# A change to a kernel

A Trainium2 kernel in Tile. Each change is traced through the code before it is run; then its result is given, and at the end why.

## The reference

~~~python
import numpy as np
import jax
import jax.numpy as jnp
def _softmax(x, axis=-1):
    return jax.nn.softmax(x, axis=axis)
def _gelu(x):
    return jax.nn.gelu(x, approximate=True)
def _silu(x):
    return jax.nn.silu(x)
def _sigmoid(x):
    return jax.nn.sigmoid(x)
def _layernorm(x, axis=-1, eps=1e-5):
    m = jnp.mean(x, axis=axis, keepdims=True)
    v = jnp.var(x, axis=axis, keepdims=True)
    return (x - m) / jnp.sqrt(v + eps)
def _scatter_add(tgt, idx, src, axis=0):
    return tgt.at[idx].add(src)
def _segment_sum(src, seg, n):
    return jax.ops.segment_sum(src, seg, n)
kernel_name = 'mk_conv_seq_d2_conv_nchw512_64207e'
def setup_inputs(seed: int = 0):
    np.random.seed(seed)
    _w = jnp.asarray
    def _rec_inputs():
        import jax
        import jax.numpy as jnp
        _gk = jax.random.key(seed)
        x = -0.0002928 + 1 * jax.random.normal(jax.random.fold_in(_gk, 1), (8, 512, 32, 32), jnp.float32)
        return x
    x = _rec_inputs()
    def _L0_conv_setup():
        import jax, jax.numpy as jnp
        import numpy as np
        GROUPS = 8
        N_HEADS = 8
        EPS = 1e-05
        key = jax.random.key(seed)
        ks = jax.random.split(key, 3)
        B, C, H, W = (8, 512, 32, 32)
        x = jax.random.normal(ks[0], (B, C, H, W), dtype=jnp.float32)
        qkv_w = jax.random.normal(ks[1], (3 * C, C), dtype=jnp.float32) * (1.0 / np.sqrt(C))
        proj_w = jax.random.normal(ks[2], (C, C), dtype=jnp.float32) * (1.0 / np.sqrt(C))
        return {'x': x, 'norm_gamma': jnp.ones((C,), jnp.float32), 'norm_beta': jnp.zeros((C,), jnp.float32), 'qkv_w': qkv_w, 'qkv_b': jnp.zeros((3 * C,), jnp.float32), 'proj_w': proj_w, 'proj_b': jnp.zeros((C,), jnp.float32)}
    _L0_conv_all = _L0_conv_setup()
    _L0_conv_in = {k: v for k, v in _L0_conv_all.items() if k in ('norm_gamma', 'norm_beta', 'qkv_w', 'qkv_b', 'proj_w', 'proj_b', )}
    del _L0_conv_all
    def _L1_conv_setup():
        import jax, jax.numpy as jnp
        import numpy as np
        EPS = 1e-05
        GROUPS = 8
        NUM_HEADS = 8
        def _group_norm(x, w, b):
            B, C, H, W = x.shape
            xg = x.reshape(B, GROUPS, -1)
            mean = xg.mean(axis=-1, keepdims=True)
            var = xg.var(axis=-1, keepdims=True)
            xn = ((xg - mean) * jax.lax.rsqrt(var + EPS)).reshape(B, C, H, W)
            return xn * w[None, :, None, None] + b[None, :, None, None]
        key = jax.random.key(seed)
        ks = jax.random.split(key, 6)
        C = 512
        s = 1.0 / np.sqrt(C)
        return {'x': jax.random.normal(ks[0], (8, C, 32, 32), dtype=jnp.float32), 'gn_w': jnp.ones((C,), jnp.float32), 'gn_b': jnp.zeros((C,), jnp.float32), 'wq': jax.random.normal(ks[1], (C, C), jnp.float32) * s, 'bq': jnp.zeros((C,), jnp.float32), 'wk': jax.random.normal(ks[2], (C, C), jnp.float32) * s, 'bk': jnp.zeros((C,), jnp.float32), 'wv': jax.random.normal(ks[3], (C, C), jnp.float32) * s, 'bv': jnp.zeros((C,), jnp.float32), 'wp': jax.random.normal(ks[4], (C, C), jnp.float32) * s, 'bp': jnp.zeros((C,), jnp.float32)}
    _L1_conv_all = _L1_conv_setup()
    _L1_conv_in = {k: v for k, v in _L1_conv_all.items() if k in ('gn_w', 'gn_b', 'wq', 'bq', 'wk', 'bk', 'wv', 'bv', 'wp', 'bp', )}
    del _L1_conv_all
    return {
        "x": x,
        "L0_conv_norm_gamma": _L0_conv_in["norm_gamma"],
        "L0_conv_norm_beta": _L0_conv_in["norm_beta"],
        "L0_conv_qkv_w": _L0_conv_in["qkv_w"],
        "L0_conv_qkv_b": _L0_conv_in["qkv_b"],
        "L0_conv_proj_w": _L0_conv_in["proj_w"],
        "L0_conv_proj_b": _L0_conv_in["proj_b"],
        "L1_conv_gn_w": _L1_conv_in["gn_w"],
        "L1_conv_gn_b": _L1_conv_in["gn_b"],
        "L1_conv_wq": _L1_conv_in["wq"],
        "L1_conv_bq": _L1_conv_in["bq"],
        "L1_conv_wk": _L1_conv_in["wk"],
        "L1_conv_bk": _L1_conv_in["bk"],
        "L1_conv_wv": _L1_conv_in["wv"],
        "L1_conv_bv": _L1_conv_in["bv"],
        "L1_conv_wp": _L1_conv_in["wp"],
        "L1_conv_bp": _L1_conv_in["bp"],
    }
def reference(x, L0_conv_norm_gamma, L0_conv_norm_beta, L0_conv_qkv_w, L0_conv_qkv_b, L0_conv_proj_w, L0_conv_proj_b, L1_conv_gn_w, L1_conv_gn_b, L1_conv_wq, L1_conv_bq, L1_conv_wk, L1_conv_bk, L1_conv_wv, L1_conv_bv, L1_conv_wp, L1_conv_bp):
    import jax
    import jax.numpy as jnp
    def _L0_conv_ref(x, norm_gamma, norm_beta, qkv_w, qkv_b, proj_w, proj_b):
        import jax, jax.numpy as jnp
        import numpy as np
        GROUPS = 8
        N_HEADS = 8
        EPS = 1e-05
        B, C, H, W = x.shape
        nh = N_HEADS
        hd = C // nh
        scale = hd ** (-0.5)
        S = H * W
        xg = x.reshape(B, GROUPS, -1)
        mean = xg.mean(axis=-1, keepdims=True)
        var = xg.var(axis=-1, keepdims=True)
        xn = ((xg - mean) * jax.lax.rsqrt(var + EPS)).reshape(B, C, H, W)
        xn = xn * norm_gamma[None, :, None, None] + norm_beta[None, :, None, None]
        qkv = jnp.einsum('oc,bchw->bohw', qkv_w, xn) + qkv_b[None, :, None, None]
        qkv = qkv.reshape(B, 3, nh, hd, S)
        q, k, v = (qkv[:, 0], qkv[:, 1], qkv[:, 2])
        attn = jax.nn.softmax(jnp.einsum('bhds,bhdt->bhst', q, k) * scale, axis=-1)
        out = jnp.einsum('bhst,bhdt->bhds', attn, v).reshape(B, C, H, W)
        return x + jnp.einsum('oc,bchw->bohw', proj_w, out) + proj_b[None, :, None, None]
    def _L1_conv_ref(x, gn_w, gn_b, wq, bq, wk, bk, wv, bv, wp, bp):
        import jax, jax.numpy as jnp
        import numpy as np
        EPS = 1e-05
        GROUPS = 8
        NUM_HEADS = 8
        def _group_norm(x, w, b):
            B, C, H, W = x.shape
            xg = x.reshape(B, GROUPS, -1)
            mean = xg.mean(axis=-1, keepdims=True)
            var = xg.var(axis=-1, keepdims=True)
            xn = ((xg - mean) * jax.lax.rsqrt(var + EPS)).reshape(B, C, H, W)
            return xn * w[None, :, None, None] + b[None, :, None, None]
        B, C, H, W = x.shape
        n_heads = NUM_HEADS
        d = C // n_heads
        scale = 1.0 / np.sqrt(d)
        x_flat = x.reshape(B, C, H * W).transpose(0, 2, 1)
        xn = _group_norm(x, gn_w, gn_b).reshape(B, C, H * W).transpose(0, 2, 1)
        q = (xn @ wq.T + bq).reshape(B, H * W, n_heads, d)
        k = (xn @ wk.T + bk).reshape(B, H * W, n_heads, d)
        v = (xn @ wv.T + bv).reshape(B, H * W, n_heads, d)
        attn = jnp.einsum('bnhd,bmhd->bhnm', q, k) * scale
        attn = jax.nn.softmax(attn, axis=-1)
        out = jnp.einsum('bhnm,bmhd->bnhd', attn, v).reshape(B, H * W, C)
        out = out @ wp.T + bp
        out = out + x_flat
        return out.transpose(0, 2, 1).reshape(B, C, H, W)
    def _gn(v, G=32, eps=1e-5):
        B_, C_, H_, W_ = v.shape
        g = v.reshape(B_, G, C_ // G, H_, W_)
        m = jnp.mean(g, axis=(2, 3, 4), keepdims=True)
        s = jnp.var(g, axis=(2, 3, 4), keepdims=True)
        return ((g - m) / jnp.sqrt(s + eps)).reshape(v.shape)
    def _ln_c(v, eps=1e-6):
        m = jnp.mean(v, axis=1, keepdims=True)
        s = jnp.var(v, axis=1, keepdims=True)
        return (v - m) / jnp.sqrt(s + eps)
    def _ln_t(v, eps=1e-5):
        m = jnp.mean(v, axis=-1, keepdims=True)
        s = jnp.var(v, axis=-1, keepdims=True)
        return (v - m) / jnp.sqrt(s + eps)
    def _to_tokens(v):
        B_, C_, H_, W_ = v.shape
        return v.reshape(B_, C_, H_ * W_).transpose(0, 2, 1)
    def _from_tokens(t, like):
        B_, C_, H_, W_ = like.shape
        return t.transpose(0, 2, 1).reshape(B_, C_, H_, W_)
    x = _L0_conv_ref(x, L0_conv_norm_gamma, L0_conv_norm_beta, L0_conv_qkv_w, L0_conv_qkv_b, L0_conv_proj_w, L0_conv_proj_b)
    x = _L1_conv_ref(x, L1_conv_gn_w, L1_conv_gn_b, L1_conv_wq, L1_conv_bq, L1_conv_wk, L1_conv_bk, L1_conv_wv, L1_conv_bv, L1_conv_wp, L1_conv_bp)
    return x
~~~

## The kernel

This version passes the check below. Parts that the changes do not touch are left out, as marked.

~~~python
from collections import deque
from contextlib import ExitStack
import concourse.bass as bass
import concourse.tile as tile
from concourse import mybir
from concourse._compat import with_exitstack
from concourse.masks import make_identity
F32 = mybir.dt.float32
BF16 = mybir.dt.bfloat16
I32 = mybir.dt.int32
AF = mybir.ActivationFunctionType
ALU = mybir.AluOpType
# ... lines 13 to 16 left out
P = 128
B, C, H, W = 8, 512, 32, 32
S = H * W
# ... lines 20 to 24 left out
NC = C // P
NT = S // P
HALF = S // 2
# ... lines 28 to 32 left out
RP = 32
NQ = P // RP
CH = C // 2
A11, S3, A12, A22, S1, S2, S4 = range(7)
NW = 7
K, V, Q, O = range(4)
FACTOR = {1: A11, 2: A12, 3: S4, 4: A22, 5: S1, 6: S2, 7: S3}
ORDER = (1, 5, 6, 2, 7, 3, 4)
# ... lines 41 to 48 stand in the diff
PLACE = {2: (0, 0), 6: (0, 1), 5: (1, 1), 7: (1, 0)}
DEEP_V = 3
ROUNDS = {0: ((O, 0), (K, 1)), 1: ((V, 1), (Q, 1)), 2: ((O, 1),), 3: ((V, 0),)}
OUTER_V = (1, 6, 7, 2, 3, 5, 4)
class Env:
    def vec(self, layer, which, cc):
        at = layer * NVEC + which + cc
# ... lines 56 to 71 left out
):
    nc = tc.nc
    xpool = ctx.enter_context(tc.tile_pool(name="xpool", bufs=2))
    acts = ctx.enter_context(tc.tile_pool(name="acts", bufs=1))
    epool = ctx.enter_context(tc.tile_pool(name="epool", bufs=PARTS + RING))
# ... lines 77 to 81 left out
    out_bias = acts.tile([P, 2, NC], F32, name="out_bias")
    out_step = acts.tile([P, 2, 2], F32, name="out_step")
    bias_step = acts.tile([P, 2, 2, 2], F32, name="bias_step")
    lmax = acts.tile([RP, 2, RP], F32, name="lmax")
    nc.gpsimd.memset(lmax, 1.0)
    rmax = acts.tile([RP, 2, RP], F32, name="rmax")
    nc.gpsimd.memset(rmax, 1.0)
    jobs = [(b0 + i, layer) for b0 in range(0, B, 2) for layer in range(2) for i in range(2)]
# ... lines 90 to 92 left out
    def later(delay, fn):
        todo.append((clock[0] + delay, fn))
    def advance(us):
        clock[0] += us
        due = sorted((t for t in todo if t[0] <= clock[0]), key=lambda t: t[0])
        for t in due:
            todo.remove(t)
            t[1]()
    def banks(half, use):
        if half in ps:
            ps.pop(half)[0].__exit__(None, None, None)
        turns[0] += 1
        guard = tc.tile_pool(
            name=f"ps{half}_{turns[0]}", bufs=2 if use == "two" else 1, space=PSUM,
            side=("left", "right")[half], reuse_waits="tile",
# ... lines 108 to 140 left out
    def fetch():
        if not plan or len(held) == RING:
            return
        key = plan.popleft()
        n, which, o = key
        layer = jobs[n][1]
        w = epool.tile([P, NW, P], F32, tag="e", name=f"w_{which}_{n}_{o}")
        held[key] = w
        if (which, layer, o) in deep and not (which == V and n < DEEP_V):
            nc.sync.dma_start(w, deep[which, layer, o])
        else:
            if o in BLOCK:
                src = raw_block(layer, which, *BLOCK[o])
            else:
                src = factors[which, layer][:, FACTOR[o]]
            nc.sync.dma_start(wide(w), src)
            if which != V:
                raw.add(key)
# ... lines 159 to 164 left out
        for part in range(4):
# ... lines 166 to 169 left out
    def deep_round(which, layer):
        box = []
        def start():
            t = acts.tile([P, NW, NW, P], F32, tag="deep", name=f"round_{which}_{layer}")
            box.append(t)
            for i in range(2):
                for j in range(2):
                    nc.sync.dma_start(
                        t[:, 2 * j + i, 0:4, :].rearrange("p (cc h) o -> p cc (h o)", cc=2),
                        raw_block(layer, which, i, j),
                    )
        def outer_(part):
            factor(box[0][:, :, 0:4, :], part)
        def store_outer():
            w = box[0][:, :, 0:4, :].rearrange("p f (c h) o -> p f c (h o)", c=2)
            store_factors(w, layer, which)
        def inner(part):
            factor(box[0].rearrange("p f a o -> p a f o"), part)
        def store(o):
            keep = wdram.tile([P, NW, P], F32, name=f"deep_{which}_{layer}_{o}")
            nc.sync.dma_start(keep, box[0][:, FACTOR[o]])
            deep[which, layer, o] = keep
        first = [lambda part=part: outer_(part) for part in range(4)]
        second = [lambda part=part: inner(part) for part in range(4)]
        return start, first, store_outer, second, [lambda o=o: store(o) for o in OUTER]
# ... lines 195 to 205 left out
    class Norm:
# ... lines 207 to 222 left out
        def sums(self, cc):
            nc.scalar.activation(
                xn[0][:, cc, :], xs[self.b][:, cc, :], AF.Identity, accum_out=self.mv[:, cc, 0:1]
            )
# ... lines 227 to 235 left out
        def sums_alone(self, cc):
            off, mv = self.off[:, cc : cc + 1], self.mv[:, cc, :]
            def first():
# ... lines 239 to 250 left out
        def groups(self):
# ... lines 252 to 263 left out
            for h in range(2):
                src = dg[h * NC : (h + 1) * NC].rearrange("c k -> (c k)").unsqueeze(0)
# ... lines 266 to 275 left out
        def apply(self, cc, cols=slice(0, S), scalar=True):
            to_, x, one = xn[0][:, cc, cols], xs[self.b][:, cc, cols], slice(cc, cc + 1)
# ... lines 278 to 281 left out
            else:
                nc.vector.tensor_scalar(
                    to_, x, self.mul[:, one], self.off[:, one], ALU.mult, ALU.add
                )
        def by_products(self, c, half, tag):
# ... lines 287 to 293 left out
            def deviation():
                pm = box.pop()
# ... lines 296 to 303 left out
            def power():
                nc.vector.tensor_scalar(dev, box.pop(), EPS, None, ALU.add)
# ... lines 306 to 312 left out
    def norm_steps(n):
        norm = Norm(n)
        def place():
            xn[0] = acts.tile([P, NC, S], F32, tag="xn", name=f"xn_{n}")
# ... lines 317 to 320 left out
        if n == 1:
            reads = [place] + [lambda cc=cc: norm.sums(cc) for cc in range(NC)]
# ... lines 323 to 325 left out
            return reads, [norm.groups, factors] + [lambda cc=cc: norm.apply(cc) for cc in range(NC)]
        reads = [lambda cc=cc, sh=sh: norm.stat(cc, sh) for cc in range(NC) for sh in range(2)]
        reads.append(norm.gather)
        steps = [norm.groups, factors] + [lambda cc=cc: norm.apply(cc) for cc in range(NC)]
        return reads, steps
    xn, tx, to = [None], [None], [None]
    qt, kt, vt = [None], [None], [None]
    def combine(src, t, part):
        b11, b12 = src[:, 0:2, :HALF], src[:, 0:2, HALF:]
        b21, b22 = src[:, 2:4, :HALF], src[:, 2:4, HALF:]
        if part == 0:
            nc.vector.tensor_sub(t[:, 0], b12, b11)
        elif part == 1:
            nc.vector.tensor_sub(t[:, 1], b22, t[:, 0])
        elif part == 2:
            nc.vector.tensor_sub(b12, b22, b12)
        else:
            nc.vector.tensor_sub(t[:, 2], b21, t[:, 1])
    def right(src, t, o):
        if o in (4, 5, 6):
            return t[:, {5: 0, 6: 1, 4: 2}[o]]
# ... lines 347 to 352 stand in the diff
            r = xn[0].rearrange("p (j a) (t b e) -> p j a t b e", a=2, t=2, b=2)
            def blk(a, b):
                return r[:, :, a, :, b, :]
            def at(c):
# ... lines 357 to 364 left out
        if part == 0:
            nc.vector.tensor_sub(at(0), blk(0, 1), blk(0, 0))
        elif part == 1:
            nc.vector.tensor_sub(at(1), blk(1, 1), at(0))
        elif part == 2:
# ... lines 370 to 372 left out
    def chain(product, put5, put, z, y, u, w):
        def step(o):
# ... lines 375 to 377 left out
            elif o == 5:
                put5(w)
            elif o == 6:
                nc.scalar.copy(u, z)
            elif o == 2:
                put(0, 0, y)
            elif o == 7:
                put(1, 1, z)
            elif o == 3:
                put(0, 1, u)
            else:
                put(1, 0, z)
        return step
    def half_phase(n, which, group, order):
        steps = []
        begins.clear()
        for i in range(2):
            by = {b: bank(i, b, f"{b}_{which}_{n}_{i}") for b in ("zyuv", "uvzy")[i]}
            product, put5, put, begin = group(i)
            steps.append(chain(product, put5, put, *(by[b] for b in "zyuv")))
# ... lines 398 to 400 left out
        for o in order:
            key = (n, which, o)
            turns = (1, 0) if o == order[-1] and n > 0 else (0, 1)
            def first(o=o, i=turns[0]):
                steps[i](o)
                advance(1.72)
            def second(o=o, key=key, i=turns[1]):
                steps[i](o)
# ... lines 409 to 411 left out
            thunks += [first, second]
        return thunks
    def v_phase(n, order, first=None):
        vt[0] = acts.tile([P, NT, C], F32, tag="v", name=f"v_{n}")
        dst, src = vt[0], xn[0]
        def group(i):
            s5 = epool.tile([P, 2, HALF], F32, tag="e", name=f"s5_{n}_{i}")[:, 0, :]
            begun = []
            def one(o, ps, ti, cc, start):
                w = first[:, FACTOR[o]] if first is not None else wide(held[n, V, o])
                t0 = (2 * i + ti) * P
                nc.tensor.matmul(
                    ps[:, ti * CH : (ti + 1) * CH],
                    right(src, tx[0], o)[:, cc, t0 : t0 + P], w[:, cc, :],
# ... lines 426 to 438 left out
            def put(oh, sh, ps):
                t0 = sh * NT // 2 + 2 * i
                to_ = dst[:, t0 : t0 + 2, oh * CH : (oh + 1) * CH]
                if sh == 0:
                    nc.scalar.copy(to_, tokens(ps))
                else:
                    nc.vector.tensor_add(to_, tokens(ps), tokens(s5))
            return product, lambda ps: nc.scalar.copy(s5, ps), put, begin
        return half_phase(n, V, group, order)
    def sums_of_four(r, slots):
        def blk(a, b):
            return r[:, a, b * QT : (b + 1) * QT]
        def first():
            nc.vector.tensor_sub(slots[0], blk(0, 1), blk(0, 0))
            nc.vector.tensor_sub(slots[1], blk(1, 1), slots[0])
        def second():
            nc.vector.tensor_sub(slots[2], blk(1, 1), blk(0, 1))
            nc.vector.tensor_sub(slots[3], blk(1, 0), slots[1])
        return first, second
    class OutputSums:
        def __init__(self, n):
            self.n, self.src, self.at = n, qt[0], {}
        def steps(self, c):
            def first():
                n = self.n
                if c == 2:
                    t = to[0][:, 3].rearrange("p a (b e) -> p (a b) e", b=2)
                    slots = [t[:, i, :] for i in range(4)]
                elif c == 3:
                    slots = []
                    for i in range(2):
                        t = apool.tile([P, HALF], F32, tag="px", name=f"os_{n}_{c}_{i}")
                        slots += [t[:, :QT], t[:, QT:]]
                else:
                    if c == 4:
                        t = apool.tile([P, 2, HALF], F32, tag="rb", name=f"os_{n}_{c}", bufs=1)
                    else:
                        t = apool.tile([P, 2, HALF], F32, tag="acc", name=f"os_{n}_{c}")
# ... lines 477 to 483 stand in the diff
        dst = {}
        with_v = n >= DEEP_V
        kinds = ((V,) if with_v else ()) + ((O,) if outs else ()) + (K, Q)
        chains = [(which, o) for which in kinds for o in (OUTER_V if which == V else OUTER)]
        base = len(OUTER) if with_v else 0
# ... lines 489 to 498 left out
        def p_tile(key, name, uses):
            while len(holds) >= PARTS:
                assert soonest or values or outer
# ... lines 502 to 506 left out
        def next_work(c, forced=False, limit=None):
# ... lines 508 to 514 left out
            if planned and planned[0][1] <= now and not forced:
                _, _, _, us, fn = planned.popleft()
            elif fits(shared):
                us, fn = shared.popleft()
            elif not shared and fits(soonest):
                us, fn = soonest.popleft()
            elif planned and planned[0][0] <= now and not forced:
                _, _, _, us, fn = planned.popleft()
            elif not shared and not soonest and fits(values):
                us, fn = values.popleft()
            elif outer:
                if outer[0] not in free and (room < ADD or ready.get(outer[0], 0.0) > start):
                    return False
                fn = outer.popleft()
                us = 0.0 if fn in free else ADD
            elif extra and extra[0][0] <= c - base and room > 0.65:
                us, fn = 0.65, extra.popleft()[1]
            else:
                return False
            fn()
            spend(us)
            return True
        def pump(c, limit):
# ... lines 538 to 549 stand in the diff
                (0.0, 28.5, 4, 0.7, c4[1]), (27.0, 30.5, 5, 0.75, c5[0]), (27.0, 31.5, 5, 0.7, c5[1]),
                (0.0, 33.0, 6, 1.14, combined[2]), (31.0, 34.5, 6, 0.75, c6[0]),
                (31.0, 35.5, 6, 0.7, c6[1]),
            ):
                planned.append((since, by, for_, us, fn))
        def job(which):
            return n - 1 if which == O else n
        fives, unread = {}, []
        def quarter(which, oh, sh):
            if which == V:
                return vt[0][:, 4 * sh : 4 * sh + 4, oh * CH : (oh + 1) * CH]
            return dst[which][:, 2 * oh : 2 * oh + 2, sh * HALF : (sh + 1) * HALF]
        def begin(c):
            which, o = chains[c]
            m = job(which)
            b, layer = jobs[m]
            if o == OUTER[0] and which in (K, Q):
                name = "k" if which == K else "q"
                dst[which] = acts.tile([P, NC, S], F32, tag=name, name=f"{name}_{n}")
# ... lines 569 to 572 left out
            if which == O and not with_v and c in (3, 4):
                soon.extend(outs.steps(c + 2))
            if which == O:
                while any(for_ <= c - base for _, _, for_, _, _ in planned):
                    planned.popleft()[-1]()
            if which == V and c == 1:
                vt[0] = acts.tile([P, NT, C], F32, tag="v", name=f"v_{n}")
            if which == O or o not in PLACE:
                uses = {1: 2, 6: 2, 5: 2, 7: 2}.get(o, 1) if which == O else 2 if o == 1 else 1
                e = p_tile((which, o), f"p_{n}_{c}", uses)
                if which == V:
# ... lines 584 to 590 left out
            fives[which, o] = s5
            half = (c + len(chains)) % 2
            ends = c + 1 == len(chains)
            names = "yvzu" if ends else ("vyuz", "zyuv")[(c // 2) % 2]
# ... lines 595 to 601 stand in the diff
                if o in (4, 5, 6):
                    d = deep_t[0][:, :, {5: 0, 6: 1, 4: 2}[o], :]
                else:
                    d = deep_x[0][:, :, {1: 0, 7: 1, 2: 2, 3: 3}[o], :]
                sums = [d[:, i, :] for i in range(4)]
            moving = {
                1: r[:, 0, :QT], 2: r[:, 1, :QT], 3: r[:, 1, QT:],
                5: sums[0], 6: sums[1], 7: sums[2], 4: sums[3],
            }
            lhs = held[m, which, o]
            def bias(oo):
# ... lines 613 to 615 left out
                if which == O:
# ... lines 617 to 623 left out
            def product(i, ps, start):
                if which == V:
# ... lines 626 to 636 left out
            def put(oo, ph, ps):
                if which == V:
                    nc.scalar.copy(
                        e[:, 2 * ph : 2 * ph + 2, oo * P : (oo + 1) * P],
                        ps.rearrange("p (t c) -> p t c", t=2),
                    )
                    return
                to_ = e[:, oo, ph * QT : (ph + 1) * QT]
                b = bias(oo)
                if ph == 0:
                    if b is None:
                        nc.scalar.copy(to_, ps)
                    else:
                        nc.scalar.activation(to_, ps, AF.Identity, bias=b)
                elif ends and oo == 1:
                    nc.scalar.activation(to_, ps, AF.Identity, bias=b)
                    nc.vector.tensor_add(to_, to_, s5)
                elif b is None:
                    nc.vector.tensor_add(to_, ps, s5)
                else:
                    nc.vector.scalar_tensor_tensor(to_, ps, b, s5, ALU.add, ALU.add)
            return chain(product, lambda ps: nc.scalar.copy(s5, ps), put, z, y, u, w)
        def end(c):
# ... lines 660 to 664 left out
            def add(to_, a, b, frees):
                def go():
                    nc.vector.tensor_add(to_, a, b)
                    let_go((which, frees))
                ready[go] = clock[0] + BEHIND
                outer.append(go)
            if which == V:
                def add_five():
                    unread.remove(c)
                    to_ = p(o)[:, 2:4, :].rearrange("p t (o c) -> p t o c", o=2)
                    five = fives[V, o].rearrange("p (t c) -> p t c", t=2).unsqueeze(2)
                    nc.vector.tensor_add(to_, to_, five.to_broadcast([P, 2, 2, P]))
                def plus(to_, a):
                    def go():
                        nc.vector.tensor_add(p(to_), p(to_), p(a))
                        let_go((V, a))
# ... lines 681 to 695 left out
            if which == O:
                b, layer = jobs[m]
                xt = xs[b]
                def more(oh, sh, part, moved=False):
                    cols = slice(sh * HALF, (sh + 1) * HALF)
                    to_ = xt[:, 2 * oh : 2 * oh + 2, cols]
                    def go():
                        if moved:
                            nc.gpsimd.dma_start(to_, p(part), accum_op=ALU.add)
                        else:
                            nc.vector.tensor_add(to_, to_, p(part))
                        let_go((which, part))
                        parts[oh, sh] -= 1
                        waiting[oh, sh] -= 1
                        if layer == 1 and parts[oh, sh] == 0:
                            rows = slice(oh * CH, (oh + 1) * CH)
                            later(8.0 if moved else 2.0, lambda: nc.sync.dma_start(
                                out[b, rows, cols].rearrange("(c p) s -> p c s", p=P), to_
                            ))
# ... lines 715 to 718 left out
                    elif waiting[oh, sh] == 1:
# ... lines 720 to 746 left out
        live, parts = {}, {(0, 0): 2, (0, 1): 3, (1, 1): 2, (1, 0): 2}
        waiting, free = dict.fromkeys(parts, 0), []
        soon, outer = deque(early), deque()
        def thunk(i, c, j):
            def go():
                if with_v and not began:
                    began.append(clock[0])
                    free_at[0] = clock[0] + TAIL
                if j == 0:
                    live[c] = begin(c)
                order = LAST_ORDER if c + 1 == len(chains) else ORDER
                live[c](order[j])
                if with_v:
                    if chains[c][0] != V and order[j] in (7, 3):
                        spend(0.38)
                    pump(c, limits[i] and clock[0] + limits[i])
                elif order[j] in (7, 3):
                    if soon:
                        soon.popleft()()
                    elif outer:
                        outer.popleft()()
                        while outer and outer[0] in free:
                            outer.popleft()()
                    elif extra and extra[0][0] <= c:
                        extra.popleft()[1]()
                if j == 6:
                    end(c)
                    if c + 1 == len(chains):
                        while outer:
                            outer.popleft()()
                        assert not shared and not soonest and not values and not planned
                advance(takes(c))
# ... lines 779 to 783 left out
        at = sorted((7 * c + 2 * j, c, j) for c in range(len(chains)) for j in range(7))
        at = [(c, j) for _, c, j in at]
# ... lines 786 to 810 left out
        at = slice(sh * QT, (sh + 1) * QT)
# ... lines 812 to 816 left out
    def last_sums(sh):
        def start():
            if sh == 0:
                tx[0] = acts.tile([P, 3, 2, HALF], F32, tag="t", name="t_last")
            nc.vector.tensor_sub(last_right(sh, 5), last_right(sh, 7), last_right(sh, 1))
        def second():
# ... lines 823 to 828 left out
    def last_proj(n, w, sh):
# ... lines 830 to 851 left out
        def put(oh, ph, ps):
            to_ = quarter(oh, ph)
            for a in range(2):
                oc = 2 * oh + a
                nc.vector.scalar_tensor_tensor(
                    to_[:, a], chunks(ps)[:, a], out_bias[:, layer, oc : oc + 1], to_[:, a],
                    ALU.add, ALU.add,
                )
                nc.sync.dma_start(
                    out[b, oc * P : (oc + 1) * P, sh * HALF + ph * QT : sh * HALF + (ph + 1) * QT],
                    to_[:, a],
                )
        step = chain(product, put5, put, z, y, u, w5)
# ... lines 865 to 867 left out
    class Attention:
        def __init__(self, n):
            self.n, self.q, self.k, self.v = n, qt[0], kt[0], vt[0]
            if n + 1 == len(jobs):
                self.groups = [(hp, sh) for sh in range(2) for hp in range(HP)]
            else:
                self.groups = [(hp, sh) for hp in range(HP) for sh in range(2)]
            self.steps = [(g, kc) for g in range(len(self.groups)) for kc in range(NT)]
            self.es, self.acc, self.po = {}, {}, {}
            self.summed, self.due = {}, {}
        def scores(self, i, tag="sc"):
            n, q, k = self.n, self.q, self.k
            groups, steps, es = self.groups, self.steps, self.es
            g, kc = steps[i]
            hp, sh = groups[g]
# ... lines 883 to 896 left out
        def add(self, i):
            g, kc = self.steps[i]
            first = 2 * self.pairs(g)
            if kc < first:
                return
            kc -= first
            acc, e = self.acc, self.es[i]
            if kc == 1:
                acc[g] = apool.tile([P, 2, HALF], F32, tag="acc", name=f"acc_{self.n}_{g}")
                nc.vector.tensor_add(acc[g], self.es[i - 1], e)
# ... lines 907 to 913 stand in the diff
            def add():
                nc.vector.tensor_add(self.acc[g], self.acc[g], self.summed.pop(i))
                if kc == 2 * self.pairs(g) - 1:
                    self.reduce(g)
            self.due[i + LEAD + LANDING] = add
        def values(self, i):
            n, v = self.n, self.v
            groups, steps, es, po = self.groups, self.steps, self.es, self.po
            g, kc = steps[i]
            hp, sh = groups[g]
            if kc == 0:
                po[g] = two_banks("po", f"po_{n}_{g}")
            e = es.pop(i)
            if kc < 2 * self.pairs(g):
                self.summed[i] = e
            for h in range(2):
                r = slice(h * HD, (h + 1) * HD)
                for j in range(2):
                    d0 = (2 * hp + j) * HD
                    nc.tensor.matmul(
                        po[g][j * HD : (j + 1) * HD, h, :], v[r, kc, d0 : d0 + HD], e[r, j, :],
                        start=(kc == 0), stop=(kc == NT - 1),
                    )
        def finish(self, g):
            self.take(g)
            if not self.pairs(g):
                self.reduce(g)
        def take(self, g, middle=None):
            n, q = self.n, self.q
            hp, sh = self.groups[g]
            to_ = q[:, hp, sh * HALF : (sh + 1) * HALF]
            p = self.po.pop(g)
            px = apool.tile([P, HALF], F32, tag="px", name=f"px_{n}_{g}")
            nc.scalar.copy(px, p[:, 0, :])
            if middle is None:
                nc.vector.tensor_add(to_, p[:, 1, :], px)
# ... lines 950 to 953 left out
            nc.vector.tensor_add(to_, py, px)
        def reduce(self, g):
            n, q, m = self.n, self.q, g % 2
            hp, sh = self.groups[g]
            if m == 0:
                self.r = small.tile([P, NQ, 2, RP], F32, tag="r", name=f"r_{n}_{g}", bufs=1)
            nc.vector.tensor_reduce(
                self.r[:, 0, m, :], self.acc.pop(g).rearrange("p j (b e) -> p (j b) e", e=RP), AX.X,
# ... lines 962 to 965 left out
            before = self.groups[g - 1]
# ... lines 967 to 970 left out
            r, first = self.r, slice(0, RP)
            ends = g + 1 == len(self.groups)
# ... lines 973 to 975 left out
            def gather():
                for i in range(1, NQ):
                    src, to_ = r[i * RP : (i + 1) * RP, 0], r[first, i]
                    if ends:
                        nc.vector.tensor_copy(to_, src)
                    else:
                        nc.sync.dma_start(to_, src)
            def invert():
                inv = ri[first].rearrange("p m j b -> p m (j b)")
                nc.vector.tensor_reduce(lt, r[first].rearrange("p a m b -> p m b a"), AX.X, ALU.add)
                nc.vector.reciprocal(inv, lt)
                box.append(apool.tile([P, 2, HALF], F32, tag="rb", name=f"rb_{n}_{g}", bufs=1))
                if ends:
                    for i in range(1, NQ):
                        nc.vector.tensor_copy(
                            ri[i * RP : (i + 1) * RP, :, 0, :], ri[first, :, i * RP // HD, :]
# ... lines 992 to 1005 left out
            def spread():
                if ends:
                    nc.vector.transpose(
                        box[0].rearrange("p m (b e) -> p m b e", e=RP),
                        ri[:, :, 0, :].unsqueeze(3).to_broadcast([P, 2, RP // 2, RP]),
                    )
            def normalise():
                nc.vector.tensor_mul(place, place, box[0])
            times = (0.0, 0.2, 7.6, 8.2) if ends else (0.0, 7.6, 7.7, 16.2)
            for at, step in zip(times, (gather, invert, spread, normalise)):
                later(at, step)
        def run(self, chores, moves, taken=False):
            steps = self.steps
            self.add(1)
            self.add(2)
            self.values(0)
            for at in (chores, moves):
                if 2 in at:
                    at[2]()
            for i in range(3, len(steps) + LEAD):
                if i < len(steps):
                    self.scores(i)
                self.values(i - LEAD)
                g, kc = steps[i - LEAD]
                if kc % 2 == 1 and kc < 2 * self.pairs(g):
                    self.add_pair(i - LEAD)
# ... lines 1032 to 1046 stand in the diff
        worst = small.tile([RP, 2, RP], F32, tag="rt", name="worst", bufs=1)[:, 0, :]
        nc.vector.tensor_copy(worst, lmax[:, 0, :])
        nc.vector.tensor_reduce(worst[:, 0:1], lmax[:, 0, :], AX.X, ALU.max)
        turned = small.tile([RP, 2, RP], F32, tag="lt", name="turned", bufs=1)[:, 0, :]
        nc.vector.transpose(turned, worst)
        top = small.tile([1, 1], F32, tag="top", name="top")
        nc.vector.tensor_reduce(top, turned[0:1, :], AX.X, ALU.max)
        nc.vector.tensor_scalar(env.sound, top, SUM_LIMIT, None, ALU.is_le)
    def sums(n):
        def start():
            tx[0] = acts.tile([P, 3, 2, HALF], F32, tag="t", name=f"t_{n}")
# ... lines 1058 to 1074 stand in the diff
        made = []
        def sums_(part, direct):
            if not made:
                made.append(True)
                d = acts.tile([P, 4, 7, QT], F32, tag="deep", name=f"deep_{n}")
                deep_x[0], deep_t[0] = d[:, :, :4, :], d[:, :, 4:, :]
            inner_sums(part, direct)
        return [
            lambda part=part, direct=direct: sums_(part, direct)
            for direct in (True, False) for part in range(4)
        ]
    def extend_plan(n):
        plan.extend((n, V, o) for o in (OUTER_V if n >= DEEP_V else ORDER))
        plan.extend((n - 1, O, o) for o in (OUTER if n >= DEEP_V else ORDER))
        plan.extend((n, which, o) for which in (K, Q) for o in OUTER)
    def make_out_bias(layer):
        rows, bvb = [], []
        def load():
# ... lines 1093 to 1114 left out
        return load, [lambda oc=oc: add_up(oc) for oc in range(NC)]
# ... lines 1116 to 1155 left out
    first = v_phase(0, (1, 5, 2, 6, 7, 3, 4), v0)
    quarter1, quarter2 = slice(0, QT), slice(QT, HALF)
    left, right_ = slice(0, HALF), slice(HALF, S)
# ... lines 1159 to 1164 left out
        for _ in range(2):
# ... lines 1166 to 1214 left out
    first[2]()
# ... lines 1216 to 1223 left out
    first[3]()
# ... lines 1225 to 1227 left out
    first[4]()
    combine(xn[0], tx[0], 1)
    factor(k0, 0)
    factor(v0, 2)
    first[5]()
    combine(xn[0], tx[0], 2)
    for part in (1, 2, 3):
        factor(k0, part)
    factor(v0, 3)
    combine(xn[0], tx[0], 3)
    store_factors(k0, 0, K)
    for layer in range(2):
        for i, which in enumerate((BK, BQ)):
# ... lines 1241 to 1245 left out
    def first_plan():
        plan.extend((0, which, o) for which in (K, Q) for o in OUTER)
        for _ in range(RING):
            fetch()
    for i, step in enumerate(deep_steps(0)):
        later(0.2 + 1.7 * i if i < 4 else 5.2 + 1.7 * i, step)
    later(5.0, first_plan)
    later(21.0, lambda: store_factors(v0, 0, V))
    for thunk in first[6:-1]:
        thunk()
    advance(0.0)
    rest = first[-1:]
    extra = deque((0, lambda part=part: factor(q0, part)) for part in range(4))
    extra.append((1, lambda: store_factors(q0, 0, Q)))
    load, bias_steps = make_out_bias(0)
    extra.append((6, load))
    extra.extend((9, fn) for fn in bias_steps)
    reads, steps = norm_steps(1)
    for n in range(-1, len(jobs)):
        last = n + 1 == len(jobs)
        outs = None
        if n >= 0:
            chores, moves = {}, {}
            def put(i, fn):
# ... lines 1270 to 1296 stand in the diff
                if n == 0:
                    for i, fn in zip((3, 3, 4, 5, 6, 8, 10, 11, 12, 13, 15), reads):
                        put(i, fn)
                    at = (22, 30, 34, 35, 37, 38, 41, 44, 47, 50)
                elif n >= DEEP_V:
                    for i, fn in enumerate(reads):
                        put(3 + i, fn)
# ... lines 1304 to 1311 stand in the diff
                        put(at, fn)
                else:
                    for at, fn in zip((57, 58, 59, 60), deep_first[4:]):
# ... lines 1315 to 1324 stand in the diff
                if jobs[n][1] == 1 and jobs[n][0] + 2 < B:
                    ahead.append((11, lambda b=jobs[n][0] + 2: (x_tile(b), load_x(b))))
                both, plan_sums = deep_phases(n + 1, ahead, outs)
                att.run(chores, moves, True)
# ... lines 1329 to 1331 left out
                if n + 2 < len(jobs):
                    reads, steps = norm_steps(n + 2)
                att.take(len(att.groups) - 1, both[0])
# ... lines 1335 to 1338 left out
                att = Attention(n + 1)
                att.scores(0)
                att.scores(1)
                banks(1, "two")
                att.scores(2, "po")
                continue
            att.run(chores, moves)
            banks(0, "one")
            banks(1, "one")
            if last:
                for i, fn in enumerate(last_sums(1)):
                    later(7.0 + 0.8 * i, fn)
# ... lines 1351 to 1354 left out
            outs = OutputSums(n)
            out_sums(n, outs)
            first = v_phase(n + 1, ORDER)
            for thunk in first[:-1]:
                thunk()
            rest = first[-1:]
            extra = deque()
            if jobs[n][1] == 1 and jobs[n][0] + 2 < B:
                extra.append((11, lambda b=jobs[n][0] + 2: (x_tile(b), load_x(b))))
            if n == 1:
                load, bias_steps = make_out_bias(1)
                extra.append((8, load))
                extra.extend((11, fn) for fn in bias_steps)
            if n + 2 < len(jobs):
                reads, steps = norm_steps(n + 2)
                if n + 2 <= DEEP_V:
                    extra.extend((15, fn) for fn in reads)
        both, _ = deep_phases(n + 1, extra, outs, deep_first[:4] if outs else ())
# ... lines 1373 to 1379 left out
        att = Attention(n + 1)
        att.scores(0)
        att.scores(1)
        banks(1, "two")
        att.scores(2, "po")
    for half in (1, 0):
        ps.pop(half)[0].__exit__(None, None, None)
# ... lines 1387 to 1390 left out
):
# ... lines 1392 to 1396 left out
    acts = ctx.enter_context(tc.tile_pool(name="gacts", bufs=1))
# ... lines 1398 to 1564 left out
def kernel(**inputs):
# ... lines 1566 to 1569 left out
    c0, c1 = "L0_conv_", "L1_conv_"
# ... lines 1571 to 1609 left out
~~~

## The check

Each version is built for the chip and then run in the instruction-level simulator with its race detector on. The run must end, and the outputs must be finite and agree with the reference within bounds. A version can fail by a data race, a semaphore race, a deadlock, NaN or inf, wrong values, a read of memory that it has not written, or a refusal by the build. The simulator fills memory that was never written with NaN and refuses most reads of bytes that still belong to an earlier tile. Tile gives a tile its slot at its first write; tiles of one tag take their slots in the order in which the code first writes them, while other ready work may be reordered; a deadlock over slots is found when the kernel is built.

## Change 1, to the kernel above

~~~diff
--- before.py
+++ after.py
@@ -41,8 +41,8 @@
 OUTER = (1, 2, 6, 5, 7, 3, 4)
 LAST_ORDER = (1, 5, 6, 7, 2, 3, 4)
 QT = HALF // 2
-RING = 6
-PARTS = 6
+RING = 5
+PARTS = 7
 LANDING = 5
 BLOCK = {1: (0, 0), 2: (0, 1), 4: (1, 1)}
 AHEAD, TAIL, SLACK, BEHIND, ADD = 0.8, 12.0, 0.6, 1.2, 1.24
@@ -347,6 +347,21 @@
         rows = 0 if o in (1, 7) else 2
         cols = slice(0, HALF) if o in (1, 2) else slice(HALF, S)
         return src[:, rows : rows + 2, cols]
+    def out_right(src, t, o):
+        b11, b12 = src[:, 0:2, :HALF], src[:, 0:2, HALF:]
+        b21, b22 = src[:, 2:4, :HALF], src[:, 2:4, HALF:]
+        return {1: b11, 5: b12, 2: b21, 3: b22}[o] if o in (1, 5, 2, 3) else t[:, {7: 0, 6: 1, 4: 2}[o]]
+    def out_combine(src, t, part):
+        b11, b12 = src[:, 0:2, :HALF], src[:, 0:2, HALF:]
+        b21, b22 = src[:, 2:4, :HALF], src[:, 2:4, HALF:]
+        if part == 0:
+            nc.vector.tensor_sub(b12, b12, b11)
+        elif part == 1:
+            nc.vector.tensor_sub(t[:, 1], b22, b12)
+        elif part == 2:
+            nc.vector.tensor_sub(t[:, 0], t[:, 1], b11)
+        else:
+            nc.vector.tensor_sub(t[:, 2], b21, t[:, 1])
     def inner_sums(part, direct):
         if direct:
             d = deep_x[0]
@@ -477,7 +492,7 @@
                     t = t.rearrange("p a (b e) -> p (a b) e", b=2)
                     slots = [t[:, i, :] for i in range(4)]
                 self.at[c] = slots
-                self.pair = sums_of_four(right(self.src, to[0], OUTER[c]), slots)
+                self.pair = sums_of_four(out_right(self.src, to[0], OUTER[c]), slots)
                 self.pair[0]()
             return [first, lambda: self.pair[1]()]
     def deep_phases(n, extra, outs=None, early=()):
@@ -538,12 +553,12 @@
             while free_at[0] < clock[0] + AHEAD and next_work(c, limit=limit):
                 pass
         def plan_sums():
-            start, combined = out_combines(n - 1, outs)
+            combined = out_combines(n - 1, outs)
             c0, c1, c2, c3, c4, c5, c6 = (outs.steps(c) for c in range(7))
             later(6.2, c0[0])
             later(6.9, c0[1])
             for since, by, for_, us, fn in (
-                (0.0, 13.5, 2, 1.14, start), (0.0, 15.0, 1, 0.75, c1[0]), (0.0, 16.0, 1, 0.7, c1[1]),
+                (0.0, 15.0, 1, 0.75, c1[0]), (0.0, 16.0, 1, 0.7, c1[1]),
                 (0.0, 17.5, 2, 1.14, combined[0]), (0.0, 19.0, 2, 0.75, c2[0]),
                 (0.0, 20.0, 2, 0.7, c2[1]), (0.0, 21.5, 3, 0.75, c3[0]), (0.0, 22.5, 3, 0.7, c3[1]),
                 (0.0, 25.5, 4, 1.14, combined[1]), (0.0, 27.5, 4, 0.75, c4[0]),
@@ -595,7 +610,7 @@
             taken = {b: bank(half, b, f"{b}d_{n}_{c}")[:, :QT] for b in sorted(names, key="yuvz".index)}
             z, y, u, w = (taken[b] for b in names)
             if which == O:
-                r = right(outs.src, to[0], o)
+                r = out_right(outs.src, to[0], o)
                 sums = outs.at[c - base]
             else:
                 r = right(xn[0], tx[0], o)
@@ -907,7 +922,10 @@
             elif kc > 1:
                 nc.vector.tensor_add(acc[g], acc[g], e)
         def pairs(self, g):
-            return 0 if g + 1 == len(self.groups) else 2
+            left = len(self.groups) - 1 - g
+            if left == 0 and self.n + 1 == len(jobs):
+                return 0
+            return 3 if self.n < 4 and left > 2 else 2
         def add_pair(self, i):
             g, kc = self.steps[i]
             nc.gpsimd.dma_start(self.summed[i], self.summed.pop(i - 1), accum_op=ALU.add)
@@ -1032,15 +1050,15 @@
                 if i in self.due:
                     self.due.pop(i)()
                 if kc == NT - 1:
-                    if taken and g + 1 == len(self.groups):
-                        self.reduce(g)
-                    else:
+                    if not taken or g + 1 < len(self.groups):
                         self.finish(g)
                     advance(0.85)
                 for at in (chores, moves):
                     if i in at:
                         at[i]()
                 advance(1.71)
+            for i in sorted(self.due):
+                self.due.pop(i)()
     def judge():
         nc.vector.tensor_max(lmax, lmax, rmax)
         nc.vector.tensor_max(lmax[:, 0, :], lmax[:, 0, :], lmax[:, 1, :])
@@ -1058,17 +1076,18 @@
             combine(xn[0], tx[0], 0)
         return [start] + [lambda part=part: combine(xn[0], tx[0], part) for part in (1, 2, 3)]
     def out_combines(n, outs):
-        def start():
-            to[0] = acts.tile([P, 4, 2, HALF], F32, tag="k", name=f"to_{n}")
-            combine(outs.src, to[0], 0)
         def part(i):
-            return lambda: combine(outs.src, to[0], i)
-        return start, [part(i) for i in (1, 2, 3)]
+            def go():
+                if i == 1:
+                    to[0] = acts.tile([P, 4, 2, HALF], F32, tag="k", name=f"to_{n}")
+                out_combine(outs.src, to[0], i)
+            return go
+        return [part(i) for i in (1, 2, 3)]
     def out_sums(n, outs):
-        start, parts = out_combines(n, outs)
+        parts = out_combines(n, outs)
         c0, c1, c2, c3, c4 = (outs.steps(c) for c in range(5))
-        steps = c0 + [start] + c3 + c1 + [parts[0]] + c2 + [parts[1]] + c4 + [parts[2]]
-        times = (0.1, 1.0, 2.5, 4.5, 5.5, 6.5, 7.5, 8.6, 14.0, 15.8, 16.5, 17.5, 19.2, 21.0)
+        steps = c0 + c3 + c1 + [parts[0]] + c2 + [parts[1]] + c4 + [parts[2]]
+        times = (0.1, 1.0, 4.5, 5.5, 6.5, 7.5, 8.6, 14.0, 15.8, 16.5, 17.5, 19.2, 21.0)
         for at, step in zip(times, steps):
             later(at, step)
     def deep_steps(n):
@@ -1270,27 +1289,31 @@
                 while i in chores:
                     i += 1
                 chores[i] = fn
+                return i
+            def put_rounds():
+                at = 2 if n < 2 else 9
+                for made in ROUNDS.get(n, ()):
+                    load, first, store_outer, second, stores = deep_round(*made)
+                    moves[at] = load
+                    at += 3
+                    for fn in first:
+                        at = put(at + 1, fn)
+                    if made in ((O, 1), (V, 1)):
+                        moves[at + 1] = store_outer
+                        at += 4
+                    for fn in second:
+                        at = put(at + 1, fn)
+                    for fn in stores:
+                        at += 2
+                        moves[at] = fn
+                    at += 2
             if last:
                 w = last_weights(n)
                 for i, fn in enumerate(last_sums(0)):
                     put(49 + 3 * i, fn)
             else:
-                at = 2 if n < 2 else 9
-                for made in ROUNDS.get(n, ()):
-                    load, first, store_outer, second, stores = deep_round(*made)
-                    moves[at] = load
-                    at += 4
-                    for i, fn in enumerate(first):
-                        put(at + i, fn)
-                    at += 4
-                    if made in ((O, 1), (V, 1)):
-                        moves[at] = store_outer
-                        at += 4
-                    for i, fn in enumerate(second):
-                        put(at + i, fn)
-                    for i, fn in enumerate(stores):
-                        moves[at + 4 + 2 * i] = fn
-                    at += 18
+                if n == 0:
+                    put_rounds()
                 for i, (_, fn) in enumerate(extra):
                     put(2 + i, fn)
                 at = (10, 19, 22, 24, 26, 28, 36, 39, 42, 45)
@@ -1304,8 +1327,13 @@
                     at = (18, 25, 26, 28, 30, 31, 33, 35, 37, 39)
                 elif n + 1 == DEEP_V:
                     at = (10, 19, 22, 24, 26, 28, 30, 32, 35, 38)
-                for i, fn in zip(at, steps + sums(n + 1)):
+                for i, fn in zip(at, steps):
                     put(i, fn)
+                if n > 0:
+                    put_rounds()
+                for i, fn in zip(at[len(steps) :], sums(n + 1)):
+                    put(i, fn)
+                put(48, lambda q=att.q: out_combine(q, None, 0))
                 deep_first = deep_steps(n + 1)
                 if n + 1 >= DEEP_V:
                     for at, fn in zip((41, 43, 45, 47, 49, 51, 53, 55), deep_first):
@@ -1315,10 +1343,11 @@
                         put(at, fn)
                 def begin_plan():
                     extend_plan(n + 1)
-                    for _ in range(RING):
-                        fetch()
-                put(61 if n + 1 < DEEP_V else 56, begin_plan)
-            assert max(chores, default=0) < NT * len(att.groups)
+                    fetch()
+                    fetch()
+                for at, fn in zip((57, 60, 62), (begin_plan, fetch, fetch)):
+                    put(at, fn)
+            assert max([*chores, *moves], default=0) < NT * len(att.groups)
             if n + 1 >= DEEP_V and not last:
                 outs = OutputSums(n)
                 ahead = deque()
~~~

### Trace

1. Hunks in order.
- Constants: `RING` 6→5, `PARTS` 6→7; `epool` has bufs `PARTS + RING`, 12 before and after.
- New `out_right`/`out_combine`: `b12` of the attention output is rewritten in place, and slots 0, 1, 2 of `to` hold the other combinations.
- `OutputSums.steps` and `begin` read through `out_right`.
- `plan_sums`: the `start` entry is dropped.
- `pairs`: 3 for early jobs with `left > 2`, 0 only for the last group of the last job, else 2.
- `run`: the last group is no longer reduced directly, and `self.due` is flushed after the loop.
- `out_combines`/`out_sums`: the `to` tile (tag "k") is made at part 1; 13 steps against 13 times.
- Driver: `put` returns its index, `put_rounds` spaces the rounds anew, `out_combine(q, None, 0)` goes to chore 48, and the fetches are spread out.

2. Algebra. Old: t0=b12−b11, t1=b22−t0, b12:=b22−b12, t2=b21−t1; factor 5 reads t0 and 7 reads b12. New: b12:=b12−b11, t1=b22−b12, t0=t1−b11, t2=b21−t1. Here t0 = b22−(b12−b11)−b11 = b22−b12, which is factor 7's value. `out_right` sends 5 to b12, and 7, 6, 4 to t0, t1, t2. `t=None` at part 0 is harmless, since only `b12` and `b11` are touched. The algebra closes.

3. Is b12 final at chore 48? It holds hp 0 and 1 with sh=1, so groups 1 and 3. `values(0)` precedes the loop, which starts at `range(3, ...)` with `self.values(i - LEAD)`, so LEAD is 2. Group 3 with three pairs has its last pair at step 29, handled at i=31 and due at 29+2+5=36. Its `normalise` comes 16.2 later. Nine advances of 1.71 plus the 0.85 at i=41 give 16.24, so it fires in the last advance of i=44. With two pairs it is earlier. Chore 48 is safe.

4. Three pairs: is `acc[g]` there when the first due add runs? `first` is 6, so acc is made at kc=7. The line calling `add` in the loop is left out; the printed `self.add(1)` and `self.add(2)` fit index i, hence loop trip 8g+7. The first pair (kc=1) is due at 8g+1+7=8g+8. That is one trip later, and the next group's acc starts no earlier than 8g+13, after the reduce at 8g+12. No conflict is shown.

5. Last group, n=0. `left` is 0 and `n + 1` is not `len(jobs)`, so `pairs` gives 2. The pairs are at steps 57 and 59, due at 64 and 66. The loop is `range(3, 66)`, so i=65 is the last trip and key 66 is met only by `for i in sorted(self.due)`. `sorted` makes a list, so popping is legal. By then `acc[7]` exists, made at step 61. `finish` skips `reduce`, because `pairs` is not zero. So `reduce(7)` runs once, but after the two advances of i=65 (0.85 and 1.71).

6. Who relied on the earlier time? `reduce` has `ends` true for g=7, with times `(0.0, 0.2, 7.6, 8.2)`. `normalise` does `tensor_mul(place, place, box[0])` on q 8.2 after the reduce. Before the change, `finish` reduced inside i=65 before 2.56 of advance, so at the return of `run` the multiply lay 8.2−2.56=5.64 ahead. Now it lies the full 8.2 ahead.

7. Readers for n=0, where `run` is followed by `banks` (no advance) and `out_sums(n, outs)`. Steps and times pair as c0 at 0.1 and 1.0, c3 at 4.5 and 5.5, c1 at 6.5 and 7.5, part 1 at 8.6, c2 at 14.0 and 15.8, and the rest from 16.5. c0 reads b11 and c3 reads b12, both finished. c1 is `OUTER[1]`=2, which `out_right` sends to b21 = `src[:, 2:4, :HALF]`, hp 2 and 3 with sh=0. Group 6 is (3, 0), so row a=1 of that block is group 6's output. `reduce` keeps m=0 and m=1 in one `r` and one `box`, so groups 6 and 7 are normalised together by the call at 8.2. Does anything put that multiply ahead of c1? `advance` sorts the due entries: 6.5 and 7.5 sort before 8.2 even when all are due in one call. Before the change 5.64 came before 6.5, so the order has flipped. Lines 1351 to 1354 stand between, after a body for `if last:`; no printed advance for n=0 is among them.

8. What do the early reads hold? `take` has written the raw sum of exp·v into q, without the softmax denominator. c1 then forms slots[0]=blk(0,1)−blk(0,0) from the finished row, slots[1]=blk(1,1)−slots[0], slots[2]=blk(1,1)−blk(0,1) and slots[3]=blk(1,0)−slots[1], with blk(1,·) larger by the denominator, a sum over 1024 keys. Are the slots rebuilt later? `self.at[c] = slots` is set once, and `begin` takes `sums = outs.at[c - base]` for c=1 with base 0. Moving operands 6, 7 and 4 come from the raw values, while 1, 2 and 3 are read from q after the multiply. The inner products no longer belong to one matrix. Tile orders accesses to the same bytes as they are written, so no race and no NaN follows: the read is legal and finite, with the wrong content.

9. n=1 takes the same path. For n≥2 the `taken` path plans c1 with `since` 0.0, but `free_at[0] = clock[0] + TAIL` sets 12.0 at the start, so the later multiply is less exposed. Part 1 at 8.6 still follows 8.2.

10. Rounds for n=1, default `at`. The first round loads at move 2, factors at chores 6–9, stores the outer at 10, factors at 14–17 and stores at 19..31. The second loads at 33, factors at 37–44 and stores at 46..58. The "deep" tile of n=2 is first written by chore 57, before the store at 58 is coded. Is that a cycle over the single slot? The store at 58 needs only the factors at 41–44 and is ready work, and nothing it needs depends on the new tile. The write waits for the release. No cycle appears. For n=0 the stores end at 54. The assert on moves (58 < 64) holds, barring leftover extras.

11. The tag "k" tile `to` is now first written at part 1, after attention n has ended and before `k_{n+1}` is first written in the K chains. c1, c3 and c0 do not touch `to`, and c2, which takes slot 3, follows part 1. `plan_sums` keeps combined[0] ahead of c2. This closes. The `epool` total is unchanged, and at the end of attention about six "e" tiles plus at most four fetched ones fit in 12.

12. Weighing. The combination algebra, chore 48, the tiles and the rounds hold as far as they are printed. The delayed `reduce(7)` moves `normalise` from 5.64 to 8.2 past the end of attention, while c1's reads stay at 6.5 and 7.5. That is fixed in the emitted order, so it is certain on every schedule for jobs 0 and 1. The output projection mixes unnormalised and normalised values. The forecast is a build that finishes and a run that ends with finite, wrong outputs.

Verdict before the run: it gives wrong values (chance of passing: 8 in 100).

### Result

The version gave wrong values.

~~~text
output 0 (8, 512, 32, 32): relative error 1.648e+01 (under 2e-2 is asked for); farthest at (1, 109, 10, 7): 760.0917358398438 for -0.8019430637359619
~~~

## Trying a fix

Trace step 7 found it: in `out_sums`, c1 at 6.5 and 7.5 reads group 6's row before `normalise` at 8.2. The relative error 1.648e+01, with 760.09 for -0.80, fits unnormalised sums. Both c1 times must follow 8.2; this keeps the late reduction and c2's 14.0.

~~~diff
--- before.py
+++ after.py
@@ -1088,5 +1088,5 @@
         c0, c1, c2, c3, c4 = (outs.steps(c) for c in range(5))
         steps = c0 + c3 + c1 + [parts[0]] + c2 + [parts[1]] + c4 + [parts[2]]
-        times = (0.1, 1.0, 4.5, 5.5, 6.5, 7.5, 8.6, 14.0, 15.8, 16.5, 17.5, 19.2, 21.0)
+        times = (0.1, 1.0, 4.5, 5.5, 9.6, 11.4, 8.6, 14.0, 15.8, 16.5, 17.5, 19.2, 21.0)
         for at, step in zip(times, steps):
             later(at, step)
~~~

`advance` sorts by time, so `normalise` at 8.2 and part 1 at 8.6 are emitted before c1 at 9.6 and 11.4. Both c1 steps still precede c2 and the O chains, and the order of the "acc" tiles stays. For n of 2 and more, `TAIL` likely keeps c1 behind 8.2. What remains is a second value fault in left-out lines, such as an early reader of `q`; the printed lines show none. Chance of passing: 86 in 100.

The patched version passed the check.

The run confirms that placing c1 at 9.6 and 11.4, behind `normalise` at 8.2, cures jobs 0 and 1; the patched version was not run on a chip. The deferred reduction stays. Given up is c1's earlier start, 3.1 and 3.9 sooner. The try's word on `TAIL` for later jobs leans partly on left-out lines. `plan_sums` still gives c1 a `since` of 0.0, and c1's order in `out_sums` still rests on the clock alone, now by 1.4 (9.6 against 8.2).

## Why change 1 failed

Tile keeps the order in which the code writes accesses to the same bytes, so a reader emitted ahead of an in-place multiply gets the old content, legally. `later` takes only a delay and expresses no dependence. Before the change, `finish` reduced ahead of the last trip's advances, and 5.64 against 6.5 left 0.86 of clock as the only protection. A chip would compute the same wrong sums (not run).

The trace in hindsight. The forecast was right, and by the real cause; steps 5 to 8 decided it and hold. The runs also settle step 10's doubt about a cycle over the "deep" slot: the failing version built and ran, and the patched version passes, both with the last store at move 58 after chore 57, unless leftover extras shift them. Step 4 leaned on the left-out call of `add`, step 7 on left-out lines after `if last:` and on the left-out definition of `place`, and step 11's "about six" tiles was an estimate. Steps 4 and 11 do not carry the verdict; step 7 does, and the passing run with only the two c1 times changed bears it out.

To carry over. When a change moves clock-scheduled writes or reads, recompute when each one fires and compare every write with the readers of the same bytes that need its result, on each path that schedules them.
